# A change to a kernel

A Trainium2 kernel in Tile. Each change is traced through the code before it is run; then its result is given, and at the end why.

## The inputs

From the reference program:

~~~python
kernel_name = 'mk_xattn_ffn_d1_seqx_r4_6fd75a'
~~~

The reference program's inputs, by name, type and shape:

~~~text
x: float32 [1, 2048, 256]
ctx_1024: float32 [1, 1601, 256]
mask_BxS2_bk0: bool [1, 1601]
L0_xattn_ln_x_g: float32 [256]
L0_xattn_ln_x_b: float32 [256]
L0_xattn_ln_l_g: float32 [256]
L0_xattn_ln_l_b: float32 [256]
L0_xattn_q_gamma: float32 [64]
L0_xattn_k_gamma: float32 [64]
L0_xattn_W_q: float32 [256, 256]
L0_xattn_W_kv: float32 [256, 512]
L0_xattn_W_out: float32 [256, 256]
L0_xattn_b_out: float32 [256]
L0_ffn_w1: float32 [1024, 256]
L0_ffn_conv_w: float32 [1024, 1, 3]
L0_ffn_conv_b: float32 [1024]
L0_ffn_w2: float32 [256, 1024]
~~~

## The kernel

This version passes the check below.

~~~python
from contextlib import ExitStack
import concourse.bass as bass
import concourse.tile as tile
from concourse import mybir
from concourse.bass import ts
from concourse.masks import make_identity
from concourse._compat import with_exitstack
F32 = mybir.dt.float32
BF16 = mybir.dt.bfloat16
U8 = mybir.dt.uint8
AF = mybir.ActivationFunctionType
ALU = mybir.AluOpType
AX = mybir.AxisListType
PSUM = bass.MemoryType.PSUM
P = 128
FMAX = 3.4028234663852886e38
MAGIC = 12582912.0
LN_EPS = 1e-5
RMS_EPS = 1e-8
QUANT_EPS = 1e-5
@with_exitstack
def kernel_body(
    ctx: ExitStack,
    tc: tile.TileContext,
    x: bass.AP,
    latent_ctx: bass.AP,
    mask: bass.AP,
    ln_x_g: bass.AP,
    ln_x_b: bass.AP,
    ln_l_g: bass.AP,
    ln_l_b: bass.AP,
    q_gamma: bass.AP,
    k_gamma: bass.AP,
    w_q: bass.AP,
    w_kv: bass.AP,
    w_out: bass.AP,
    b_out: bass.AP,
    w1: bass.AP,
    conv_w: bass.AP,
    conv_b: bass.AP,
    w2: bass.AP,
    out: bass.AP,
):
    nc = tc.nc
    _, NL, D = x.shape
    NX = latent_ctx.shape[1]
    DH = q_gamma.shape[0]
    H = D // DH
    NPAIR = H * DH // P
    ND = D // P
    HID = w1.shape[0]
    NH = HID // P
    NQB = NL // P
    G = 256
    QPG = G // P
    NG = NL // G
    QW = 512
    NU = NL // QW
    NSUB = QW // P
    assert QW == 512 and NSUB * D == NPAIR * QW
    assert D == 256 and NPAIR == 2 and NL % 512 == 0
    x_t = x.rearrange("o (n p) d -> p (o n) d", p=P)
    out_t = out.rearrange("o (n p) d -> p (o n) d", p=P)
    NCB = (NX + P - 1) // P
    NLB = NL // P
    NKB = NCB + NLB
    NK = NKB * P
    const = ctx.enter_context(tc.tile_pool(name="const", bufs=1))
    sm = ctx.enter_context(tc.tile_pool(name="sm", bufs=4))
    ident = const.tile([P, P], F32, name="ident")
    make_identity(nc, ident)
    ident16 = const.tile([P, P], BF16, name="ident16")
    nc.vector.tensor_copy(ident16, ident)
    ones = const.tile([P, P], F32, name="ones")
    nc.gpsimd.memset(ones, 1.0)
    ones16 = const.tile([P, P], BF16, name="ones16")
    nc.vector.memset(ones16, 1.0)
    neg_half = const.tile([P, 2 * H], F32, name="neg_half")
    nc.gpsimd.memset(neg_half, -0.5)
    def inverse_root(x, floor, op, rows, shape, gpsimd=nc.gpsimd):
        gpsimd.tensor_scalar(x, x, floor, None, op)
        e = neg_half[:rows, : shape[-1]] if len(shape) == 1 else neg_half[
            :rows, : shape[0] * shape[1]
        ].rearrange("p (a b) -> p a b", a=shape[0])
        gpsimd.tensor_tensor(x, x, e, ALU.pow)
    wo_sb = const.tile([P, ND, D], F32, name="wo_sb")
    bo_sb = const.tile([P, D], F32, name="bo_sb")
    w1T = const.tile([P, ND, HID], BF16, name="w1T")
    w2T = const.tile([P, NH, D], BF16, name="w2T")
    cw_sb = const.tile([P, NH, 3], F32, name="cw_sb")
    cb_sb = const.tile([P, NH], F32, name="cb_sb")
    w_mean = const.tile([P, 2], F32, name="w_mean")
    maskc = const.tile([P, NCB], F32, name="maskc")
    xq_all = const.tile([P, ND, NL + 2], BF16, name="xq_all")
    units1 = const.tile([P, NQB], F32, name="units1")
    for edge in (0, NL + 1):
        nc.gpsimd.memset(xq_all[:, :, edge : edge + 1], 0.0)
    q_un = [const.tile([P, NPAIR * QW], F32, name=f"q_un{g}") for g in range(NU)]
    qT = [t.rearrange("p (j q) -> p j q", j=NPAIR) for t in q_un]
    x1 = [q_un[qb // NSUB].rearrange("p (s d) -> p s d", d=D)[:, qb % NSUB, :] for qb in range(NQB)]
    NC = QW // 32
    sel = const.tile([P, NC], F32, name="sel")
    nc.vector.tensor_copy(sel, ident[:, 0:NC])
    for base in (32, 80, 112):
        nc.vector.tensor_tensor(sel, sel, ident[:, base : base + NC], ALU.add)
    second = const.tile([P, 1], F32, name="second")
    nc.vector.memset(second, 0.0)
    for base in (32, 96):
        nc.vector.memset(second[base : base + 32, :], -1.0)
    att = ExitStack()
    keys = att.enter_context(tc.tile_pool(name="keys", bufs=1))
    kT = keys.tile([P, NPAIR, NK], F32, name="kT")
    v_sb = keys.tile([P, NKB, D], F32, name="v_sb")
    if NX % P:
        nc.gpsimd.memset(kT[:, :, NX : NCB * P], 0.0)
        nc.gpsimd.memset(v_sb[:, NCB - 1, :], 0.0)
    ring = att.enter_context(tc.tile_pool(name="ring", bufs=NCB + 1))
    mxp = att.enter_context(tc.tile_pool(name="mxp", bufs=1))
    ps_1 = ctx.enter_context(tc.tile_pool(name="ps_1", bufs=1, space=PSUM))
    ps_b = att.enter_context(tc.tile_pool(name="ps_b", bufs=3, space=PSUM))
    ps_o = att.enter_context(tc.tile_pool(name="ps_o", bufs=1, space=PSUM))
    def big(name):
        return ps_b.tile([P, 2, 512], F32, tag="big", name=name)
    def bank(name, shape, dtype=F32):
        return ps_1.tile(shape, dtype, tag="bank", name=name)
    def halves(hh):
        return slice(hh * DH, (hh + 1) * DH)
    class InOrder:
        def __init__(self, engine):
            self.engine = engine
        def __getattr__(self, name):
            def call(*args, **kwargs):
                return tc.keep_in_program_order(getattr(self.engine, name)(*args, **kwargs))
            return call
    tensor, vector = InOrder(nc.tensor), InOrder(nc.vector)
    scalar, gpsimd = InOrder(nc.scalar), InOrder(nc.gpsimd)
    units = [(g, pr) for g in range(NU) for pr in range(NPAIR)]
    mxs, staged = {}, {}
    def raw_scores(u, j, st, start=True, tensor=tensor):
        g, pr = units[u]
        for hh in range(2):
            tensor.matmul(
                st[:, hh, :], kT[halves(hh), pr, ts(j, P)], qT[g][halves(hh), pr, :],
                start=start, stop=True,
            )
    def look_ahead(u, j):
        free = u == 0
        if u not in mxs:
            mxs[u] = mxp.tile([P, 2, NC, NKB], F32, tag="mxs", name="mxs")
        st = big("sa")
        raw_scores(u, j, st, tensor=nc.tensor if free else tensor)
        yield
        if j < NCB:
            sg = ring.tile([P, 2, QW], F32, tag="sg", name="sg")
            (nc.scalar if free else scalar).activation(
                sg, st, AF.Identity, bias=maskc[:, j : j + 1]
            )
            staged[u, j] = st = sg
        yield
        (nc.vector if free else vector).tensor_reduce(
            mxs[u][:, :, :, j], st.rearrange("p h (c i) -> p h c i", i=32), AX.X, ALU.max,
            apply_transpose=True,
        )
        yield
    with tc.tile_pool(name="pro", bufs=1, side="right") as pro, tc.tile_pool(
        name="pw", bufs=2, side="right"
    ) as pw:
        groups = [(True, a, 4, P) for a in range(0, NL, 512)]
        for a in range(0, NX, 512):
            n = min(512, NX - a)
            groups.append((False, a, n // P, P) if n >= P else (False, a, 1, n))
        order = [0] + list(range(NL // 512, len(groups))) + list(range(1, NL // 512))
        groups = [groups[i] for i in order]
        toks = {}
        def load(i):
            latent, t0, nb, rows = groups[i]
            t = pw.tile([P, 4, D], F32, tag="tok", name="tok", bufs=3)
            if latent:
                nc.sync.dma_start(t, x_t[:, t0 // P : t0 // P + 4, :])
            else:
                nc.sync.dma_start(
                    t[:rows, :nb, :],
                    latent_ctx[0, t0 : t0 + nb * rows, :].rearrange("(b p) d -> p b d", p=rows),
                )
            toks[i] = t
        load(0)
        load(1)
        def column(name, src):
            t = pro.tile([P, ND], F32, name=name)
            nc.scalar.dma_start(t, src.rearrange("(c p) -> p c", p=P))
            return t
        def head_column(name, src):
            t = pro.tile([P, 1], F32, name=name)
            for i in range(P // DH):
                nc.scalar.dma_start(t[i * DH : (i + 1) * DH, :], src.rearrange("(d o) -> d o", o=1))
            return t
        lg, lb = column("lg", ln_l_g), column("lb", ln_l_b)
        wkv_sb = pro.tile([P, ND, 2 * D], F32, name="wkv_sb")
        nc.scalar.dma_start(wkv_sb, w_kv.rearrange("(c p) o -> p c o", p=P))
        wq_sb = pro.tile([P, ND, D], F32, name="wq_sb")
        nc.scalar.dma_start(wq_sb, w_q.rearrange("(c p) o -> p c o", p=P))
        kg, qg = head_column("kg", k_gamma), head_column("qg", q_gamma)
        xg, xb = column("xg", ln_x_g), column("xb", ln_x_b)
        mask8c = pro.tile([P, NCB], U8, name="mask8c")
        nc.gpsimd.memset(mask8c, 0)
        full = NX // P
        nc.scalar.dma_start(mask8c[:, :full], mask[0, : full * P].rearrange("(j p) -> p j", p=P))
        if NX % P:
            nc.scalar.dma_start(
                mask8c[: NX % P, full : full + 1], mask[0, full * P :].rearrange("(p o) -> p o", o=1)
            )
        nc.sync.dma_start(wo_sb, w_out.rearrange("(c p) o -> p c o", p=P))
        nc.sync.dma_start(bo_sb, b_out.rearrange("(o d) -> o d", o=1).to_broadcast([P, D]))
        nc.sync.dma_start(cw_sb, conv_w.rearrange("(c p) o k -> p c (o k)", p=P))
        nc.sync.dma_start(cb_sb, conv_b.rearrange("(c p) -> p c", p=P))
        def normalize(i):
            latent, _, nb, rows = groups[i]
            t = toks[i]
            st = pw.tile([P, 4, 6], F32, tag="st", name="st")
            mv = pw.tile([P, 4, 2], F32, tag="mv", name="mv")
            rs = pw.tile([P, 4], F32, tag="rs", name="rs")
            for b in range(nb):
                nc.vector.bn_stats(st[:rows, b, :], t[:rows, b, :])
                nc.vector.bn_aggr(mv[:rows, b, :], st[:rows, b, :])
            r, v = rs[:rows, :nb], mv[:rows, :nb, 1]
            if latent:
                nc.vector.tensor_scalar(r, v, 1.0 + LN_EPS, None, ALU.mult)
                inverse_root(r, LN_EPS * LN_EPS, ALU.add, rows, (nb,))
            else:
                nc.vector.tensor_copy(r, v)
                inverse_root(r, LN_EPS, ALU.add, rows, (nb,))
            for b in range(nb):
                nc.vector.tensor_scalar(
                    t[:rows, b, :], t[:rows, b, :], mv[:rows, b, 0:1], rs[:rows, b : b + 1],
                    ALU.subtract, ALU.mult,
                )
        feats = {}
        def to_features(i):
            latent, _, nb, rows = groups[i]
            g, b_ = (lg, lb) if latent else (xg, xb)
            n = nb * rows
            t = toks.pop(i)
            feats[i] = pw.tile([P, ND, 512], F32, tag="feat", name="feat")
            tp = big("tp")
            for c in range(ND):
                for b in range(nb):
                    nc.tensor.transpose(
                        tp[:, c, b * rows : (b + 1) * rows], t[:rows, b, ts(c, P)],
                        ident[:rows, :rows],
                    )
                nc.scalar.activation(
                    feats[i][:, c, :n], tp[:, c, :n], AF.Identity,
                    bias=b_[:, c : c + 1], scale=g[:, c : c + 1],
                )
        later = []
        def head_norm(src, nb, rows, gamma, dst, then):
            raw = pw.tile([P, 2, D], F32, tag="raw", name="raw", bufs=4)
            sq = pw.tile([P, 2, D], F32, tag="sq", name="sq")
            ss = pw.tile([P, 2, H], F32, tag="ss", name="ss", bufs=4)
            nc.scalar.activation(sq[:rows, :nb, :], src, AF.Square, scale=DH ** -0.5)
            nc.scalar.copy(raw[:rows, :nb, :], src)
            nc.vector.tensor_reduce(
                ss[:rows, :nb, :], sq[:rows, :nb, :].rearrange("p b (h d) -> p b h d", d=DH),
                AX.X, ALU.add,
            )
            s = ss[:rows, :nb, :]
            inverse_root(s, RMS_EPS * RMS_EPS, ALU.max, rows, (nb, H))
            def finish():
                nn = pw.tile([P, 2, D], F32, tag="nn", name="nn")
                nc.vector.tensor_tensor(
                    nn[:rows, :nb, :].rearrange("p b (h d) -> p b h d", d=DH),
                    raw[:rows, :nb, :].rearrange("p b (h d) -> p b h d", d=DH),
                    s.unsqueeze(3).to_broadcast([rows, nb, H, DH]), ALU.mult,
                )
                tp = ps_o.tile([P, NPAIR, 2 * P], F32, tag="ot", name="tph")
                for b in range(nb):
                    for j in range(NPAIR):
                        nc.tensor.transpose(
                            tp[:, j, b * rows : (b + 1) * rows], nn[:rows, b, ts(j, P)],
                            ident[:rows, :rows],
                        )
                nc.scalar.activation(dst, tp[:, :, : nb * rows], AF.Copy, scale=gamma)
                then()
            later.append(finish)
        ready = []
        def project_kv(j, nb, rows, feat, c0):
            kv = big("kv")
            for b in range(nb):
                for c in range(ND):
                    nc.tensor.matmul(
                        kv[:rows, b, :], feat[:, c, c0 + b * rows : c0 + (b + 1) * rows],
                        wkv_sb[:, c, :], start=(c == 0), stop=(c == ND - 1),
                    )
            nc.scalar.copy(v_sb[:rows, j : j + nb, :], kv[:rows, :nb, D:])
            head_norm(
                kv[:rows, :nb, :D], nb, rows, kg, kT[:, :, j * P : j * P + nb * rows],
                lambda: ready.extend(range(j, j + nb)),
            )
        def project_q(qb, feat, c0):
            qp = bank("qp", [P, 2, D])
            for b in range(2):
                for c in range(ND):
                    nc.tensor.matmul(
                        qp[:, b, :], feat[:, c, c0 + b * P : c0 + (b + 1) * P], wq_sb[:, c, :],
                        start=(c == 0), stop=(c == ND - 1),
                    )
            g, s = divmod(qb, NSUB)
            head_norm(qp, 2, P, qg, qT[g][:, :, s * P : (s + 2) * P], lambda: None)
        def parts(i):
            latent, t0, nb, rows = groups[i]
            feat = feats.pop(i)
            if latent:
                for b in range(0, nb, 2):
                    yield lambda b=b: project_q(t0 // P + b, feat, b * P)
            for b in range(0, nb, 2):
                n = min(2, nb - b)
                j = t0 // P + b + (NCB if latent else 0)
                yield lambda j=j, n=n, b=b: project_kv(j, n, rows, feat, b * P)
        normalize(0)
        nc.vector.tensor_scalar(qg, qg, DH ** -0.5, None, ALU.mult)
        to_features(0)
        normalize(1)
        nc.vector.tensor_scalar(maskc, mask8c, FMAX, -FMAX, ALU.mult, ALU.add)
        for i in range(len(groups)):
            if i + 2 < len(groups):
                load(i + 2)
            for n, part in enumerate(parts(i)):
                part()
                if n == 0 and i + 1 < len(groups):
                    to_features(i + 1)
                    if i + 2 < len(groups):
                        normalize(i + 2)
                if len(later) > 2:
                    later.pop(0)()
                for _ in range(min(2, len(ready))):
                    list(look_ahead(0, ready.pop(0)))
        while later or ready:
            if later:
                later.pop(0)()
            if ready:
                list(look_ahead(0, ready.pop(0)))
    plan = {}
    def at(k, call, first=False):
        calls = plan.setdefault(k, [])
        calls.insert(0 if first else len(calls), call)
    def quant_scales(amax, n, vector=nc.vector):
        vector.tensor_scalar(amax, amax, QUANT_EPS, None, ALU.max)
        sc = sm.tile([P, QPG], F32, tag="qsc", name="qsc")
        vector.reciprocal(sc[:, :n], amax)
        vector.tensor_scalar(sc[:, :n], sc[:, :n], 127.0, None, ALU.mult)
        return sc
    def product_units(amax, i):
        vector.tensor_scalar(amax, amax, w_mean[:, i : i + 1], 1.0 / 127.0, ALU.mult, ALU.mult)
    def as_rows(cols, n):
        cm = sm.tile([P, QPG, P], F32, tag="cm", name="cm", bufs=2)
        for i in range(n):
            gpsimd.tensor_scalar(cm[:, i, :], ones, cols[:, i : i + 1], None, ALU.mult)
        return cm
    def repeat_rows(tp, cm):
        for i in range(QPG):
            tensor.transpose(tp[:, i, :], cm[:, i, :], ident)
    wk = ctx.enter_context(tc.tile_pool(name="wk", bufs=1, side="right"))
    ptp = ctx.enter_context(tc.tile_pool(name="ptp", bufs=5, side="right"))
    acp = ctx.enter_context(tc.tile_pool(name="acp", bufs=2, side="right"))
    with att:
        shifts = {}
        def column_maxima(u):
            m1 = sm.tile([P, 2 * NC], F32, tag="m1", name="m1", bufs=2)
            vector.tensor_reduce(
                m1, mxs.pop(u).rearrange("p h c j -> p (h c) j"), AX.X, ALU.max
            )
            m4 = sm.tile([P, 4, 2 * NC], F32, tag="m4", name="m4", bufs=2)
            vector.tensor_copy(m4, m1.unsqueeze(1).to_broadcast([P, 4, 2 * NC]))
            return m4
        def transpose_maxima(m4):
            tp = big("tpm")[:, 0, :P]
            tensor.transpose(tp, m4.rearrange("p a b -> p (a b)"), ident)
            return tp
        def row_maxima(tp):
            nm = sm.tile([P, 32], F32, tag="nm", name="nm", bufs=2)
            vector.tensor_reduce(
                nm, tp.rearrange("p (a i) -> p i a", a=4), AX.X, ALU.max, negate=True
            )
            hi = sm.tile([P, 32], BF16, tag="hi", name="hi", bufs=2)
            scalar.copy(hi, nm)
            return nm, hi
        def place_maxima(nm, hi):
            val = sm.tile([P, 32], F32, tag="val", name="val", bufs=2)
            vector.scalar_tensor_tensor(val, hi, second, nm, ALU.mult, ALU.add)
            rows = wk.tile([P, NC, 32], BF16, tag="rows", name="rows", bufs=2)
            vector.tensor_tensor(
                rows, val.unsqueeze(1).to_broadcast([P, NC, 32]),
                sel.unsqueeze(2).to_broadcast([P, NC, 32]), ALU.mult,
            )
            return rows.rearrange("p c i -> p (c i)")
        def shift(st, rows, stop):
            for hh in range(2):
                tensor.matmul(
                    st[:, hh, :], ones16[halves(hh), :], rows[halves(hh), :], start=True, stop=stop
                )
        def spread_shift(u, rows):
            st = big("sh")
            shift(st, rows, True)
            nb = wk.tile([P, 2, QW], F32, tag="nb", name="nb")
            scalar.copy(nb, st)
            shifts[u] = (rows, nb)
        def subtract(u, j):
            gpsimd.tensor_tensor(staged[u, j], staged[u, j], shifts[u][1], ALU.add)
        def again(u, j):
            st = big("st")
            shift(st, shifts[u][0], False)
            raw_scores(u, j, st, start=False)
            staged[u, j] = st
        def exponential(u, j):
            pt = ptp.tile([P, 2, QW], F32, tag="pt", name="pt")
            scalar.activation(pt, staged.pop((u, j)), AF.Exp)
            return pt
        def attend(u, j, pt, ot, first, last):
            g, pr = units[u]
            for hh in range(2):
                h = 2 * pr + hh
                tensor.matmul(
                    ot[halves(hh), :], v_sb[:, j, h * DH : (h + 1) * DH], pt[:, hh, :],
                    start=first, stop=last,
                )
        def by_vector(u, b, n):
            if b == NB - 1:
                return n == 1
            return n == 1 and (b % 3 == 1 or (u == len(units) - 1 and b > 0))
        def add_up(u, b, n, pt, sums):
            acc = sums[n % 2]
            if by_vector(u, b, n):
                vector.tensor_tensor(acc, acc, pt, ALU.add)
            elif b == NB - 1:
                gpsimd.tensor_tensor(acc, acc, pt, ALU.add)
            elif b == 0:
                gpsimd.dma_start(acc, pt)
            else:
                gpsimd.dma_start(acc, pt, accum_op=ALU.add)
        def finish_unit(k, ot, sums, dst):
            vector.tensor_copy(dst, ot)
            box = {}
            acc, acd = sums
            def join():
                gpsimd.tensor_tensor(acc, acc, acd, ALU.add)
            def denominators():
                box["dn"] = bank("dn", [P, QW])
                for hh in range(2):
                    tensor.matmul(
                        box["dn"][halves(hh), :], ones[:, :DH], acc[:, hh, :],
                        start=True, stop=True,
                    )
            def divide():
                vector.reciprocal(box["dn"], box["dn"])
                vector.tensor_tensor(dst, dst, box["dn"], ALU.mult)
            for n, call in ((0, join), (1, denominators), (2, divide)):
                at(k + n, call)
        def finish_block(k, qb, oT, sub):
            box = {}
            def project_out():
                box["po"] = bank("po", [P, D])
                for c in range(ND):
                    tensor.matmul(
                        box["po"], oT[:, c, ts(sub, P)], wo_sb[:, c, :],
                        start=(c == 0), stop=(c == ND - 1),
                    )
            def residual():
                vector.tensor_tensor(x1[qb], box["po"], x1[qb], ALU.add)
                st = sm.tile([P, 6], F32, tag="st3", name="st3")
                box["mv"] = sm.tile([P, 2], F32, tag="mv3", name="mv3")
                vector.bn_stats(st, x1[qb])
                vector.bn_aggr(box["mv"], st)
            def inverse_deviation():
                inverse_root(box["mv"][:, 1:2], LN_EPS, ALU.add, P, (1,), gpsimd)
            def normalize():
                box["y"] = wk.tile([P, D], F32, tag="y", name="y")
                vector.tensor_scalar(
                    box["y"], x1[qb], box["mv"][:, 0:1], box["mv"][:, 1:2], ALU.subtract, ALU.mult
                )
                vector.tensor_reduce(
                    units1[:, qb : qb + 1], box["y"], AX.X, ALU.max, apply_absolute_value=True
                )
                box["sc"] = quant_scales(units1[:, qb : qb + 1], 1, vector)
            def quantize():
                vector.tensor_scalar(box["y"], box["y"], box["sc"][:, 0:1], None, ALU.mult)
                box["yq"] = wk.tile([P, D], BF16, tag="yq", name="yq", bufs=2)
                vector.tensor_scalar(box["yq"], box["y"], MAGIC, -MAGIC, ALU.add, ALU.add)
            def transpose():
                box["tp"] = bank("tpq", [P, ND, P], BF16)
                for c in range(ND):
                    tensor.transpose(box["tp"][:, c, :], box["yq"][:, ts(c, P)], ident16)
            def spread():
                t0 = 1 + qb * P
                scalar.copy(xq_all[:, :, t0 : t0 + P], box["tp"])
            def bias():
                gpsimd.tensor_tensor(x1[qb], x1[qb], bo_sb, ALU.add)
            for n, call in (
                (-1, bias), (0, project_out), (1, residual), (1, inverse_deviation), (2, normalize),
                (3, quantize), (3, transpose), (4, spread),
            ):
                at(k + n, call, call in (residual, spread))
        def quantize_weight(src, i):
            w_sb, box = [], {}
            def load():
                for k in range(2):
                    t = ring.tile([P, 2 * QW], F32, tag="sg", name="w_sb")
                    nc.sync.dma_start(t.rearrange("p (a d) -> p a d", d=src.shape[2]), src[:, k])
                    w_sb.append(t)
            def sums():
                box["part"] = sm.tile([P, 2], F32, tag="part", name="part")
                for k in range(2):
                    vector.tensor_reduce(
                        box["part"][:, k : k + 1], w_sb[k], AX.X, ALU.add,
                        apply_absolute_value=True,
                    )
            def total():
                box["tot"] = bank("tot", [P, 1])
                for k in range(2):
                    tensor.matmul(
                        box["tot"], ones, box["part"][:, k : k + 1], start=(k == 0), stop=(k == 1)
                    )
            def mean():
                wm = w_mean[:, i : i + 1]
                vector.tensor_scalar(
                    wm, box["tot"], 1.0 / (D * HID), QUANT_EPS, ALU.mult, ALU.max
                )
                box["wr"] = sm.tile([P, 1], F32, tag="wr", name="wr")
                vector.reciprocal(box["wr"], wm)
                box["wi"] = ring.tile([P, 4 * QW], BF16, tag="sg", name="wi")
            def part(k):
                f = w_sb[k]
                vector.tensor_scalar(f, f, box["wr"], MAGIC, ALU.mult, ALU.add)
                vector.tensor_scalar(f, f, MAGIC + 1.0, MAGIC - 1.0, ALU.min, ALU.max)
                vector.tensor_scalar(box["wi"][:, ts(k, 2 * QW)], f, -MAGIC, None, ALU.add)
            return box, load, [sums, total, mean, lambda: part(0), lambda: part(1)]
        def transpose_w1(box, c):
            wi = box["wi"].rearrange("p (a d) -> p a d", a=NH)
            tp = bank("tw1", [P, HID], BF16)
            for a in range(NH):
                tensor.transpose(tp[:, ts(a, P)], wi[:, a, ts(c, P)], ident16)
            scalar.copy(w1T[:, c, :], tp)
        def transpose_w2(box, hf):
            wi = box["wi"].rearrange("p (a d) -> p a d", a=ND)
            tp = bank("tw2", [P, NH // 2, D], BF16)
            for i in range(NH // 2):
                for a in range(ND):
                    tensor.transpose(
                        tp[:, i, ts(a, P)], wi[:, a, ts(hf * (NH // 2) + i, P)], ident16
                    )
            scalar.copy(w2T[:, ts(hf, NH // 2), :], tp)
        def weight_tasks(k):
            box1, load1, rest1 = quantize_weight(w1.rearrange("(k a p) d -> p k a d", p=P, k=2), 0)
            box2, load2, rest2 = quantize_weight(w2.rearrange("(k a p) d -> p k a d", p=P, k=2), 1)
            calls = [load1, load2, *rest1[:2], *rest2[:1], rest1[2], rest2[1], *rest1[3:], *rest2[2:]]
            calls += [lambda c=c: transpose_w1(box1, c) for c in range(ND)]
            calls += [lambda c=c: transpose_w2(box2, c) for c in range(2)]
            for n, call in enumerate(calls):
                at(k + n // 2, call)
        assert NKB == 29 and NCB == 13
        beats = [[NCB + i, i] for i in range(NCB)] + [list(range(2 * NCB, NKB))]
        NB = len(beats)
        AHEAD = NCB - 2
        early = [[0, 1, 2]] + [[i + 2] for i in range(1, AHEAD)]
        latents = iter(range(NCB, NKB))
        for i in range(1, AHEAD):
            early[i] += [next(latents) for _ in range(1 if i in (2, 5, 7, 10) else 2)]
        assert next(latents, None) is None
        pts = {}
        def unit_beat(k):
            u, b = divmod(k, NB)
            return (u, b, beats[b]) if u < len(units) else (u, b, [])
        def subtract_all(k):
            u, _, blocks = unit_beat(k)
            for j in blocks:
                if j < NCB:
                    subtract(u, j)
        spread_shift(0, place_maxima(*row_maxima(transpose_maxima(column_maxima(0)))))
        subtract_all(0)
        subtract_all(1)
        for j in beats[0]:
            if j >= NCB:
                again(0, j)
            pts[0, j] = exponential(0, j)
        oT = mx = ot = sums = None
        for k in range(len(units) * NB):
            u, b, blocks = unit_beat(k)
            v, _, following = unit_beat(k + 1)
            g, pr = units[u]
            ahead = u + 1 < len(units)
            if b == 0:
                if pr == 0:
                    oT = wk.tile([P, NPAIR, QW], F32, tag="oT", name="oT")
                ot = ps_o.tile([P, QW], F32, tag="ot", name="ot")
                sums = [acp.tile([P, 2, QW], F32, tag=t, name=t) for t in ("acc", "acd")]
                if not ahead:
                    weight_tasks(k + 4)
            pieces = plan.pop(k, [])
            for n, j in enumerate(blocks):
                if not by_vector(u, b, n):
                    add_up(u, b, n, pts[u, j], sums)
            if ahead and b == AHEAD:
                mx = column_maxima(u + 1)
            for j in following:
                if j < NCB:
                    pts[v, j] = exponential(v, j)
            looks = [look_ahead(u + 1, j) for j in early[b]] if ahead and b < AHEAD else []
            for n in range(max(1, len(looks))):
                for part in looks[n : n + 1]:
                    list(part)
                if n == 0:
                    for j in following:
                        if j >= NCB:
                            again(v, j)
                            pts[v, j] = exponential(v, j)
            if ahead and b == AHEAD + 1:
                spread_shift(u + 1, mx)
            for call in pieces:
                call()
            for n, j in enumerate(blocks):
                attend(u, j, pts[u, j], ot, (b, n) == (0, 0), (b, n) == (NB - 1, len(blocks) - 1))
            for n, j in enumerate(blocks):
                if by_vector(u, b, n):
                    add_up(u, b, n, pts[u, j], sums)
                del pts[u, j]
            if ahead and b == AHEAD:
                mx = place_maxima(*row_maxima(transpose_maxima(mx)))
            subtract_all(k + 2)
            if b == NB - 1:
                finish_unit(k + 1, ot, sums, oT[:, pr, :])
                if pr == NPAIR - 1:
                    nc.sync.dma_start(
                        q_un[g].rearrange("p (s d) -> p s d", d=D), x_t[:, ts(g, NSUB), :]
                    )
                    for sub in range(NSUB):
                        finish_block(k + 5 + 2 * sub, g * NSUB + sub, oT, sub)
    fp = ctx.enter_context(tc.tile_pool(name="fp", bufs=2))
    ps_h = ctx.enter_context(tc.tile_pool(name="ps_h", bufs=2, space=PSUM))
    ps_f = ctx.enter_context(tc.tile_pool(name="ps_f", bufs=2, space=PSUM))
    ps_y = ctx.enter_context(tc.tile_pool(name="ps_y", bufs=1, space=PSUM))
    ib_all = fp.tile([P, NL + 2], F32, name="ib_all", bufs=1)
    for edge in (0, NL + 1):
        nc.gpsimd.memset(ib_all[:, edge : edge + 1], 0.0)
    NP = NH // 2
    groups_ = [{} for _ in range(NG)]
    chunk = {}
    def small(name):
        return ps_f.tile([P, QPG, P], F32, tag="small", name=name)
    def unit_rows(g):
        cols = units1[:, g * QPG : (g + 1) * QPG]
        product_units(cols, 0)
        groups_[g]["cm"] = as_rows(cols, QPG)
    def unit_spread(g):
        tb = small("tpu")
        repeat_rows(tb, groups_[g].pop("cm"))
        scalar.copy(ib_all[:, 1 + g * G : 1 + (g + 1) * G], tb.rearrange("p i t -> p (i t)"))
    def hidden(s):
        g, c = s // NP, s % NP * 2
        ph = ps_h.tile([P, 2, 512], F32, tag="ph", name="ph")
        for j in range(2):
            for k in range(ND):
                tensor.matmul(
                    ph[:, j, : G + 2], w1T[:, k, ts(c + j, P)],
                    xq_all[:, k, g * G : g * G + G + 2], start=(k == 0), stop=(k == ND - 1),
                )
        chunk[s] = {"ph": ph}
    def dequantize(s):
        t0 = s // NP * G
        h = fp.tile([P, 2, G + 2], F32, tag="h", name="h", bufs=3)
        vector.tensor_tensor(
            h, chunk[s].pop("ph")[:, :, : G + 2],
            ib_all[:, t0 : t0 + G + 2].unsqueeze(1).to_broadcast([P, 2, G + 2]), ALU.mult,
        )
        chunk[s]["h"] = h
    def taps(s):
        g, c = s // NP, s % NP * 2
        if c == 0:
            groups_[g]["t"] = fp.tile([P, NH, G], F32, tag="t", name="t", bufs=3)
        t, h = groups_[g]["t"], chunk[s]["h"]
        side = fp.tile([P, 2, G], F32, tag="side", name="side", bufs=3)
        for j in range(2):
            scalar.activation(
                t[:, c + j, :], h[:, j, 1 : G + 1], AF.Identity,
                bias=cb_sb[:, c + j : c + j + 1], scale=cw_sb[:, c + j, 1:2],
            )
            scalar.activation(side[:, j, :], h[:, j, 0:G], AF.Copy, scale=cw_sb[:, c + j, 0:1])
        chunk[s]["side"] = side
    def last_tap(s):
        g, c = s // NP, s % NP * 2
        t, h, side = groups_[g]["t"], chunk[s]["h"], chunk[s]["side"]
        for j in range(2):
            vector.scalar_tensor_tensor(
                t[:, c + j, :], h[:, j, 2 : G + 2], cw_sb[:, c + j, 2:3], t[:, c + j, :],
                ALU.mult, ALU.add,
            )
        gpsimd.tensor_tensor(side, side, t[:, c : c + 2, :], ALU.add)
    def silu(s):
        g, c = s // NP, s % NP * 2
        scalar.activation(groups_[g]["t"][:, c : c + 2, :], chunk.pop(s)["side"], AF.Silu)
    def magnitudes(g):
        b = groups_[g]
        b["m"] = fp.tile([P, G], F32, tag="m", name="m")
        vector.tensor_reduce(
            b["m"], b["t"].rearrange("p c t -> p t c"), AX.X, ALU.max, apply_absolute_value=True
        )
    def columns(g):
        b = groups_[g]
        b["tp"] = small("tpa")
        for i in range(QPG):
            tensor.transpose(b["tp"][:, i, :], b["m"][:, ts(i, P)], ident)
    def scales(g):
        b = groups_[g]
        b["unit"] = sm.tile([P, QPG], F32, tag="am2", name="am2")
        vector.tensor_reduce(b["unit"], b.pop("tp"), AX.X, ALU.max)
        sc = quant_scales(b["unit"], QPG, vector)
        b["cm"] = as_rows(sc, QPG)
        product_units(b["unit"], 1)
    def scales_spread(g):
        b = groups_[g]
        b["tb"] = small("tpb")
        repeat_rows(b["tb"], b.pop("cm"))
    def rounding(g, c):
        b = groups_[g]
        half = b["t"][:, ts(c, NH // 2), :]
        vector.tensor_tensor(
            half, half,
            b["tb"].rearrange("p i t -> p (i t)").unsqueeze(1).to_broadcast([P, NH // 2, G]),
            ALU.mult,
        )
        if c == 0:
            b["hq"] = fp.tile([P, NH, G], BF16, tag="hq", name="hq")
        vector.tensor_scalar(
            b["hq"][:, ts(c, NH // 2), :], half, MAGIC, -MAGIC, ALU.add, ALU.add
        )
    def product(g):
        b = groups_[g]
        b["py"] = ps_y.tile([P, QPG, D], F32, tag="py", name="py")
        for i in range(QPG):
            for c in range(NH):
                tensor.matmul(
                    b["py"][:, i, :], b["hq"][:, c, ts(i, P)], w2T[:, c, :],
                    start=(c == 0), stop=(c == NH - 1),
                )
    def residual_out(g):
        b = groups_[g]
        for i in range(QPG):
            qb = g * QPG + i
            res = fp.tile([P, D], F32, tag="res", name="res", bufs=3)
            vector.scalar_tensor_tensor(
                res, b["py"][:, i, :], b["unit"][:, i : i + 1], x1[qb], ALU.mult, ALU.add
            )
            nc.sync.dma_start(out_t[:, qb, :], res)
    later_pieces = {
        6: (magnitudes,), 7: (columns, scales),
        8: (scales_spread, lambda g: rounding(g, 0)), 9: (lambda g: rounding(g, 1),),
        10: (product,), 11: (residual_out,),
    }
    last = NG * NP
    def slot(s):
        if s == 0:
            unit_spread(0)
            unit_spread(1)
            hidden(0)
        if 0 <= s - 2 < last:
            silu(s - 2)
        if s < last:
            dequantize(s)
            taps(s)
        if s % NP == 3 and s // NP + 2 < NG:
            unit_rows(s // NP + 2)
        if 0 <= s - 1 < last:
            last_tap(s - 1)
        for g in range(NG):
            for call in later_pieces.get(s - g * NP, ()):
                call(g)
            if g > 1 and s == (g - 2) * NP + 3:
                unit_spread(g)
        if s + 1 < last:
            hidden(s + 1)
    unit_rows(0)
    unit_rows(1)
    for s in range(last + NP + 4):
        for call in plan.pop(len(units) * NB + s, []):
            call()
        slot(s)
    assert not plan
_INS = [
    'x', 'ctx_1024', 'mask_BxS2_bk0',
    'L0_xattn_ln_x_g', 'L0_xattn_ln_x_b', 'L0_xattn_ln_l_g', 'L0_xattn_ln_l_b',
    'L0_xattn_q_gamma', 'L0_xattn_k_gamma', 'L0_xattn_W_q', 'L0_xattn_W_kv', 'L0_xattn_W_out',
    'L0_xattn_b_out', 'L0_ffn_w1', 'L0_ffn_conv_w', 'L0_ffn_conv_b', 'L0_ffn_w2',
]
_OUTS = [((1, 2048, 256), 'float32')]
def kernel(**inputs):
    import numpy as _np
    import concourse.bacc as _bacc
    import concourse.tile as _tile
    from concourse import mybir as _mybir
    from concourse.bass_utils import run_bass_kernel_spmd as _run
    nc = _bacc.Bacc("TRN2", target_bir_lowering=False, num_devices=1)
    arrays, args = {}, []
    for name in _INS:
        a = _np.ascontiguousarray(inputs[name])
        arrays[f"in_{name}_dram"] = a
        args.append(nc.dram_tensor(f"in_{name}_dram", a.shape, _mybir.dt.from_np(a.dtype), kind="ExternalInput").ap())
    for i, (shape, dtype) in enumerate(_OUTS):
        dt = _mybir.dt.from_np(_np.dtype(dtype))
        args.append(nc.dram_tensor(f"out_{i}_dram", shape, dt, kind="ExternalOutput").ap())
    with _tile.TileContext(nc) as tc:
        kernel_body(tc, *args)
    r = _run(nc, [arrays], core_ids=[0])
    got = tuple(r.results[0][f"out_{i}_dram"] for i in range(len(_OUTS)))
    return got[0]
~~~

## The check

Each version is built for the chip and then run in the instruction-level simulator with its race detector on. The run must end, and the outputs must be finite and agree with the reference within bounds. A version can fail by a data race, a semaphore race, a deadlock, NaN or inf, wrong values, a read of memory that it has not written, or a refusal by the build. The simulator fills memory that was never written with NaN and refuses most reads of bytes that still belong to an earlier tile. Tile gives a tile its slot at its first write; tiles of one tag take their slots in the order in which the code first writes them, while other ready work may be reordered; a deadlock over slots is found when the kernel is built. The race detector takes semaphore waits and drains, with what follows from them, as order. Queue order serves between TensorE's matmuls and transposes, except in the row-tile case below; on another engine it does not order a compute instruction's write after an earlier compute instruction's read, whatever the distance. It also counts as data races, when nothing orders them, two engines on one PSUM bank and 32-partition quadrant, reads included; two matmuls from different row tiles of one tiling mode into one bank and quadrant; and two Pool instructions in which different Q7 cores both read or both write the same 16 partitions, the cores being counted from each operand's start partition. A wait on an engine's compute instruction covers its earlier compute instructions. Most reads of SBUF or PSUM bytes last written under another tensor's name are refused, padding included.

## Change 1, to the kernel above

~~~diff
--- before.py
+++ after.py
@@ -340,9 +340,9 @@
             if ready:
                 list(look_ahead(0, ready.pop(0)))
     plan = {}
-    def at(k, call, first=False):
-        calls = plan.setdefault(k, [])
-        calls.insert(0 if first else len(calls), call)
+    MID, END = 0, 1
+    def at(k, call, when):
+        plan.setdefault((k, when), []).append(call)
     def quant_scales(amax, n, vector=nc.vector):
         vector.tensor_scalar(amax, amax, QUANT_EPS, None, ALU.max)
         sc = sm.tile([P, QPG], F32, tag="qsc", name="qsc")
@@ -373,19 +373,20 @@
             vector.tensor_copy(m4, m1.unsqueeze(1).to_broadcast([P, 4, 2 * NC]))
             return m4
         def transpose_maxima(m4):
-            tp = big("tpm")[:, 0, :P]
-            tensor.transpose(tp, m4.rearrange("p a b -> p (a b)"), ident)
+            tp = big("tpm")
+            tensor.transpose(tp[:, 0, :P], m4.rearrange("p a b -> p (a b)"), ident)
             return tp
         def row_maxima(tp):
             nm = sm.tile([P, 32], F32, tag="nm", name="nm", bufs=2)
-            vector.tensor_reduce(
-                nm, tp.rearrange("p (a i) -> p i a", a=4), AX.X, ALU.max, negate=True
-            )
             hi = sm.tile([P, 32], BF16, tag="hi", name="hi", bufs=2)
-            scalar.copy(hi, nm)
-            return nm, hi
-        def place_maxima(nm, hi):
-            val = sm.tile([P, 32], F32, tag="val", name="val", bufs=2)
+            for dst in (hi, nm):
+                vector.tensor_reduce(
+                    dst, tp[:, 0, :P].rearrange("p (a i) -> p i a", a=4), AX.X, ALU.max,
+                    negate=True,
+                )
+            return tp, nm, hi
+        def place_maxima(tp, nm, hi):
+            val = tp[:, 1, :32]
             vector.scalar_tensor_tensor(val, hi, second, nm, ALU.mult, ALU.add)
             rows = wk.tile([P, NC, 32], BF16, tag="rows", name="rows", bufs=2)
             vector.tensor_tensor(
@@ -404,8 +405,8 @@
             nb = wk.tile([P, 2, QW], F32, tag="nb", name="nb")
             scalar.copy(nb, st)
             shifts[u] = (rows, nb)
-        def subtract(u, j):
-            gpsimd.tensor_tensor(staged[u, j], staged[u, j], shifts[u][1], ALU.add)
+        def subtract(u, j, eng):
+            eng.tensor_tensor(staged[u, j], staged[u, j], shifts[u][1], ALU.add)
         def again(u, j):
             st = big("st")
             shift(st, shifts[u][0], False)
@@ -423,26 +424,31 @@
                     ot[halves(hh), :], v_sb[:, j, h * DH : (h + 1) * DH], pt[:, hh, :],
                     start=first, stop=last,
                 )
-        def by_vector(u, b, n):
-            if b == NB - 1:
-                return n == 1
-            return n == 1 and (b % 3 == 1 or (u == len(units) - 1 and b > 0))
-        def add_up(u, b, n, pt, sums):
-            acc = sums[n % 2]
-            if by_vector(u, b, n):
-                vector.tensor_tensor(acc, acc, pt, ALU.add)
+        def add_up(u, b, n, pt, sums, by_vector):
+            acc, acd, acv = sums
+            if by_vector != (n == 1 and (b % 3 == 0 or b == NB - 1 or u == len(units) - 1)):
+                return
+            if by_vector:
+                if b == 0:
+                    vector.tensor_copy(acv, pt)
+                else:
+                    vector.tensor_tensor(acv, acv, pt, ALU.add)
             elif b == NB - 1:
                 gpsimd.tensor_tensor(acc, acc, pt, ALU.add)
-            elif b == 0:
-                gpsimd.dma_start(acc, pt)
             else:
-                gpsimd.dma_start(acc, pt, accum_op=ALU.add)
-        def finish_unit(k, ot, sums, dst):
+                dst = acd if n else acc
+                if b == n:
+                    gpsimd.dma_start(dst, pt)
+                else:
+                    gpsimd.dma_start(dst, pt, accum_op=ALU.add)
+        def finish_unit(k, ot, sums, dst, only_two):
             vector.tensor_copy(dst, ot)
             box = {}
-            acc, acd = sums
+            acc, acd, acv = sums
             def join():
-                gpsimd.tensor_tensor(acc, acc, acd, ALU.add)
+                vector.tensor_tensor(acc, acc, acv, ALU.add)
+                if not only_two:
+                    vector.tensor_tensor(acc, acc, acd, ALU.add)
             def denominators():
                 box["dn"] = bank("dn", [P, QW])
                 for hh in range(2):
@@ -453,8 +459,9 @@
             def divide():
                 vector.reciprocal(box["dn"], box["dn"])
                 vector.tensor_tensor(dst, dst, box["dn"], ALU.mult)
-            for n, call in ((0, join), (1, denominators), (2, divide)):
-                at(k + n, call)
+            at(k, join, END)
+            at(k + 1, denominators, MID)
+            at(k + 1, divide, END)
         def finish_block(k, qb, oT, sub):
             box = {}
             def project_out():
@@ -495,16 +502,16 @@
             def bias():
                 gpsimd.tensor_tensor(x1[qb], x1[qb], bo_sb, ALU.add)
             for n, call in (
-                (-1, bias), (0, project_out), (1, residual), (1, inverse_deviation), (2, normalize),
-                (3, quantize), (3, transpose), (4, spread),
+                (-1, bias), (0, project_out), (0, residual), (1, inverse_deviation), (2, normalize),
+                (2, quantize), (3, transpose), (3, spread),
             ):
-                at(k + n, call, call in (residual, spread))
+                at(k + n, call, MID if call in (project_out, transpose) else END)
         def quantize_weight(src, i):
             w_sb, box = [], {}
             def load():
                 for k in range(2):
                     t = ring.tile([P, 2 * QW], F32, tag="sg", name="w_sb")
-                    nc.sync.dma_start(t.rearrange("p (a d) -> p a d", d=src.shape[2]), src[:, k])
+                    scalar.dma_start(t.rearrange("p (a d) -> p a d", d=src.shape[2]), src[:, k])
                     w_sb.append(t)
             def sums():
                 box["part"] = sm.tile([P, 2], F32, tag="part", name="part")
@@ -555,28 +562,28 @@
             calls += [lambda c=c: transpose_w1(box1, c) for c in range(ND)]
             calls += [lambda c=c: transpose_w2(box2, c) for c in range(2)]
             for n, call in enumerate(calls):
-                at(k + n // 2, call)
+                at(k + n // 2, call, END)
         assert NKB == 29 and NCB == 13
         beats = [[NCB + i, i] for i in range(NCB)] + [list(range(2 * NCB, NKB))]
         NB = len(beats)
         AHEAD = NCB - 2
-        early = [[0, 1, 2]] + [[i + 2] for i in range(1, AHEAD)]
+        early = [[0, 1, 2]]
         latents = iter(range(NCB, NKB))
         for i in range(1, AHEAD):
-            early[i] += [next(latents) for _ in range(1 if i in (2, 5, 7, 10) else 2)]
+            early.append([next(latents) for _ in range(1 if i in (2, 5, 7, 10) else 2)] + [i + 2])
         assert next(latents, None) is None
         pts = {}
         def unit_beat(k):
             u, b = divmod(k, NB)
             return (u, b, beats[b]) if u < len(units) else (u, b, [])
-        def subtract_all(k):
+        def subtract_all(k, eng):
             u, _, blocks = unit_beat(k)
             for j in blocks:
                 if j < NCB:
-                    subtract(u, j)
+                    subtract(u, j, eng)
         spread_shift(0, place_maxima(*row_maxima(transpose_maxima(column_maxima(0)))))
-        subtract_all(0)
-        subtract_all(1)
+        subtract_all(0, vector)
+        subtract_all(1, vector)
         for j in beats[0]:
             if j >= NCB:
                 again(0, j)
@@ -591,18 +598,15 @@
                 if pr == 0:
                     oT = wk.tile([P, NPAIR, QW], F32, tag="oT", name="oT")
                 ot = ps_o.tile([P, QW], F32, tag="ot", name="ot")
-                sums = [acp.tile([P, 2, QW], F32, tag=t, name=t) for t in ("acc", "acd")]
+                sums = [acp.tile([P, 2, QW], F32, tag="acc", name="acc", bufs=2), None, None]
                 if not ahead:
                     weight_tasks(k + 4)
-            pieces = plan.pop(k, [])
+            if b < NB - 2:
+                subtract_all(k + 2, gpsimd)
             for n, j in enumerate(blocks):
-                if not by_vector(u, b, n):
-                    add_up(u, b, n, pts[u, j], sums)
+                add_up(u, b, n, pts[u, j], sums, False)
             if ahead and b == AHEAD:
                 mx = column_maxima(u + 1)
-            for j in following:
-                if j < NCB:
-                    pts[v, j] = exponential(v, j)
             looks = [look_ahead(u + 1, j) for j in early[b]] if ahead and b < AHEAD else []
             for n in range(max(1, len(looks))):
                 for part in looks[n : n + 1]:
@@ -612,21 +616,30 @@
                         if j >= NCB:
                             again(v, j)
                             pts[v, j] = exponential(v, j)
+                    for j in following:
+                        if j < NCB:
+                            pts[v, j] = exponential(v, j)
             if ahead and b == AHEAD + 1:
                 spread_shift(u + 1, mx)
-            for call in pieces:
+            for call in plan.pop((k, MID), []):
                 call()
             for n, j in enumerate(blocks):
                 attend(u, j, pts[u, j], ot, (b, n) == (0, 0), (b, n) == (NB - 1, len(blocks) - 1))
+            for call in plan.pop((k, END), []):
+                call()
+            if b == 0:
+                sums[1:] = [
+                    acp.tile([P, 2, QW], F32, tag=t, name=t, bufs=1) for t in ("acd", "acv")
+                ]
             for n, j in enumerate(blocks):
-                if by_vector(u, b, n):
-                    add_up(u, b, n, pts[u, j], sums)
+                add_up(u, b, n, pts[u, j], sums, True)
                 del pts[u, j]
             if ahead and b == AHEAD:
                 mx = place_maxima(*row_maxima(transpose_maxima(mx)))
-            subtract_all(k + 2)
+            if b >= NB - 2:
+                subtract_all(k + 2, vector)
             if b == NB - 1:
-                finish_unit(k + 1, ot, sums, oT[:, pr, :])
+                finish_unit(k + 1, ot, sums, oT[:, pr, :], not ahead)
                 if pr == NPAIR - 1:
                     nc.sync.dma_start(
                         q_un[g].rearrange("p (s d) -> p s d", d=D), x_t[:, ts(g, NSUB), :]
@@ -672,36 +685,36 @@
         )
         chunk[s]["h"] = h
     def taps(s):
-        g, c = s // NP, s % NP * 2
-        if c == 0:
-            groups_[g]["t"] = fp.tile([P, NH, G], F32, tag="t", name="t", bufs=3)
-        t, h = groups_[g]["t"], chunk[s]["h"]
-        side = fp.tile([P, 2, G], F32, tag="side", name="side", bufs=3)
+        c = s % NP * 2
+        h = chunk[s]["h"]
+        pre = fp.tile([P, 2, G], F32, tag="pre", name="pre", bufs=3)
+        side = fp.tile([P, 3, G], F32, tag="side", name="side", bufs=2)
         for j in range(2):
             scalar.activation(
-                t[:, c + j, :], h[:, j, 1 : G + 1], AF.Identity,
+                pre[:, j, :], h[:, j, 1 : G + 1], AF.Identity,
                 bias=cb_sb[:, c + j : c + j + 1], scale=cw_sb[:, c + j, 1:2],
             )
             scalar.activation(side[:, j, :], h[:, j, 0:G], AF.Copy, scale=cw_sb[:, c + j, 0:1])
-        chunk[s]["side"] = side
+        scalar.activation(side[:, 2, :], h[:, 1, 2 : G + 2], AF.Copy, scale=cw_sb[:, c + 1, 2:3])
+        chunk[s].update(pre=pre, side=side)
     def last_tap(s):
-        g, c = s // NP, s % NP * 2
-        t, h, side = groups_[g]["t"], chunk[s]["h"], chunk[s]["side"]
-        for j in range(2):
-            vector.scalar_tensor_tensor(
-                t[:, c + j, :], h[:, j, 2 : G + 2], cw_sb[:, c + j, 2:3], t[:, c + j, :],
-                ALU.mult, ALU.add,
-            )
-        gpsimd.tensor_tensor(side, side, t[:, c : c + 2, :], ALU.add)
+        c = s % NP * 2
+        h, pre, side = chunk[s]["h"], chunk[s]["pre"], chunk[s]["side"]
+        gpsimd.tensor_tensor(side[:, 1, :], side[:, 1, :], side[:, 2, :], ALU.add)
+        vector.scalar_tensor_tensor(
+            pre[:, 0, :], h[:, 0, 2 : G + 2], cw_sb[:, c, 2:3], pre[:, 0, :], ALU.mult, ALU.add
+        )
+        gpsimd.tensor_tensor(pre, pre, side[:, 0:2, :], ALU.add)
     def silu(s):
         g, c = s // NP, s % NP * 2
-        scalar.activation(groups_[g]["t"][:, c : c + 2, :], chunk.pop(s)["side"], AF.Silu)
+        if c == 0:
+            groups_[g]["t"] = fp.tile([P, G, NH], F32, tag="t", name="t", bufs=3)
+        t = groups_[g]["t"][:, :, c : c + 2]
+        scalar.activation(t.rearrange("p t c -> p c t"), chunk.pop(s)["pre"], AF.Silu)
     def magnitudes(g):
         b = groups_[g]
         b["m"] = fp.tile([P, G], F32, tag="m", name="m")
-        vector.tensor_reduce(
-            b["m"], b["t"].rearrange("p c t -> p t c"), AX.X, ALU.max, apply_absolute_value=True
-        )
+        vector.tensor_reduce(b["m"], b["t"], AX.X, ALU.max, apply_absolute_value=True)
     def columns(g):
         b = groups_[g]
         b["tp"] = small("tpa")
@@ -718,26 +731,22 @@
         b = groups_[g]
         b["tb"] = small("tpb")
         repeat_rows(b["tb"], b.pop("cm"))
-    def rounding(g, c):
+    def rounding(g, i):
         b = groups_[g]
-        half = b["t"][:, ts(c, NH // 2), :]
+        part = b["t"][:, ts(i, P), :]
         vector.tensor_tensor(
-            half, half,
-            b["tb"].rearrange("p i t -> p (i t)").unsqueeze(1).to_broadcast([P, NH // 2, G]),
-            ALU.mult,
+            part, part, b["tb"][:, i, :].unsqueeze(2).to_broadcast([P, P, NH]), ALU.mult
         )
-        if c == 0:
-            b["hq"] = fp.tile([P, NH, G], BF16, tag="hq", name="hq")
-        vector.tensor_scalar(
-            b["hq"][:, ts(c, NH // 2), :], half, MAGIC, -MAGIC, ALU.add, ALU.add
-        )
+        if i == 0:
+            b["hq"] = fp.tile([P, G, NH], BF16, tag="hq", name="hq")
+        vector.tensor_scalar(b["hq"][:, ts(i, P), :], part, MAGIC, -MAGIC, ALU.add, ALU.add)
     def product(g):
         b = groups_[g]
         b["py"] = ps_y.tile([P, QPG, D], F32, tag="py", name="py")
         for i in range(QPG):
             for c in range(NH):
                 tensor.matmul(
-                    b["py"][:, i, :], b["hq"][:, c, ts(i, P)], w2T[:, c, :],
+                    b["py"][:, i, :], b["hq"][:, ts(i, P), c], w2T[:, c, :],
                     start=(c == 0), stop=(c == NH - 1),
                 )
     def residual_out(g):
@@ -779,9 +788,11 @@
     unit_rows(0)
     unit_rows(1)
     for s in range(last + NP + 4):
-        for call in plan.pop(len(units) * NB + s, []):
+        for call in plan.pop((len(units) * NB + s, MID), []):
             call()
         slot(s)
+        for call in plan.pop((len(units) * NB + s, END), []):
+            call()
     assert not plan
 _INS = [
     'x', 'ctx_1024', 'mask_BxS2_bk0',
~~~

### Trace

1. The hunks, in the diff's order.
- `at` keys `plan` by `(k, when)`.
- `transpose_maxima`, `row_maxima` and `place_maxima`: `hi` comes from its own reduce, and `val` moves to bank 1 of the "big" PSUM tile `tpm`.
- `subtract` takes an engine.
- `add_up` and `finish_unit`: three sums, `acc` (2 slots), `acd` and `acv` (1 slot each).
- `finish_unit`, `finish_block` and the weight tasks move to MID or END; the weight load goes to the scalar queue.
- `early` lists latents first; the beat loop is reordered.
- FFN: new tag "pre", `side` becomes [P,3,G] with 2 slots, `t` and `hq` become [P,G,NH], and `rounding` goes by token block.
- The tail loop pops MID, runs the slot, then pops END.

2. Maxima. TensorE writes `tp[:, 0, :P]`; two VectorE reduces read it into `hi` (bf16, SBUF) and `nm` (fp32). Are the values kept? The old `hi` was bf16 of `nm`. Rounding the negated maximum once gives the same number. `val = hi*second + nm` is `nm` where `second` is 0 and the remainder where it is -1, as before.

3. Is `val` in PSUM legal? It is an fp32 VectorE write; its inputs `hi`, `second` and `nm` lie in SBUF. The product then reads one PSUM tensor, `val`, with `sel` from SBUF. The Trainium skill forbids only a second PSUM tensor input and narrow PSUM writes. Bytes `[:, 1, :32]` are written before they are read, under the same tile. The bf16 reduce output is in SBUF with op max, so nothing is summed at low precision. Whether the builder objects to a bf16 max is not stated in the Trainium skill; this remains a small risk. The tile is live only inside one nested call chain, so it holds one of three slots with no other "big" request between.

4. Sums, with 8 units and NB = 14. At b=0, n=0: `b == n`, so a plain DMA writes `acc`. At b=0, n=1: 0%3==0, so the False pass returns and the later pass copies `pt` to `acv`; `sums[1:]` is set before that. At b=1, n=0: accumulate to `acc`. At b=1, n=1: 1%3 is 1, so `b == n` and `acd` is initialised. At b=2, n=1 it accumulates; at b=3, n=1 `acv` adds. At b=13: n=0 and n=2 go to `acc` on Pool, n=1 to `acv`. All 29 blocks are counted once. In unit 7 every n=1 goes to `acv`; `acd` is never written, and `only_two = not ahead` is true, so it is never read.

5. Can the single slots of `acd` and `acv` deadlock? `join` for unit u sits at (k+1, END), which is beat 0 of u+1. END calls run before `sums[1:]` is made, before `tensor_copy(acv, pt)`, and before the `acd` DMA of beat 1. Readers precede the next writer in code order. `acc` is read by `denominators` at beat 1 MID while the next `acc` is live: two slots suffice. `join` waits for Pool's beat-13 adds, which wait on nothing later. Closed.

6. Ring "sg", 14 slots. At beat 0 of unit u>0, `staged` j=1..12 are live, 12 slots. Look 0 takes the 13th, then `exponential(v, 1)` frees one, and looks 1 and 2 bring it to 14. Does beat 1 need a fifteenth? `early[1]` is [13, 14, 3]: look 13 takes no ring slot, then `exponential` of j=2 frees one, then look 3 takes it: 14. Every later list starts with a latent, up to i=10 with [28, 12]. Latents number 6*2+4 = 16 = 29-13, so the assertion holds.

7. Subtractions. Beat b<12 subtracts j=b+2 on Pool and exponentiates j=b+1, subtracted one beat before. At b=11, k+2 holds [26,27,28], none below 13. At b=12, after `spread_shift(u+1)`, VectorE subtracts j=0 of u+1, and at b=13 j=1. Exponential 0 is at beat 13 and exponential 1 at the next beat 0. Both follow. The preloop covers unit 0 in the same way. At b=12 and b=13 of unit 7 the block list at k+2 is empty.

8. Tag "pt", 5 slots. Beat 12 has 2 live and 3 following; beat 13 has 3 live and 2 following. Both total 5, and earlier beats total 4. The first-write order is latent first, the same order in ScalarE's program. Closed.

9. Tag "bank", one slot. From unit end k: `dn` at +2 (MID write, END read); `po` at +5, 7, 9, 11; `tpq` at +8, 10, 12, 14. No two share a beat, and each is read in the END of its own beat. Weight tasks start at 102: `tot` is written at 103 and read at 104, the second written at 105 and read at 106, then `tw1` at 108 and `tw2` at 109. The `dn` of unit 6 is at 99, and blocks of unit 5 end at 97. No crossing.

10. Weight loads at 102 END on the scalar queue: j=0..5 of unit 7 have been exponentiated, so 7 ring slots are free and 4 are asked for. Their prior readers come earlier on ScalarE, so no cycle. `wi` takes two more, 6 in all.

11. Block stages. `bias` at K-1 END, `project_out` K MID, `residual` K END, `inverse_deviation` K+1, `normalize` then `quantize` K+2 END, `transpose` K+3 MID, `spread` K+3 END. Each producer precedes its reader. `oT` is divided at +2 and read from +5 to +11; its slot is rewritten at +14. For the last unit (k=111), block 15 is spread at 125, slot 13. Group 5 needs block 12's first token through `hidden(20)` at slot 19; block 12 is spread at 119. `unit_rows(6)` at slot 19 also follows.

12. FFN taps. Channel c: `pre` has the middle tap and bias, VectorE adds the third tap, and `side[:,0]` the first. Channel c+1: `side[:,1] += side[:,2]` brings the third tap, then `pre += side[:,0:2]`. Sums are complete. `pre` lives slots s to s+2, where `silu(s-2)` precedes `taps(s)`: 3 slots are enough. `side` is used in s and s+1: `taps(s+2)` follows `last_tap(s)`, so two suffice. Pool operands all start at partition 0, so cores keep to their own partitions.

13. `t` is now first written by `silu`. NH is 8 (each weight half is 1024 = 4*256), NP is 4. Silus for group g fill c=0,2,4,6 in slots 4g+2..4g+5; `magnitudes` reads all of it at 4g+6. Both views are [P,2,256] in the activation. The last read is at 4g+9, and the fourth tile starts at 4g+14. The innermost reduction is over NH, as intended.

14. `rounding`: `part` is [P,128,8], the scale `tb[:, i, :]` is broadcast over NH, a single PSUM input. `hq[:, ts(i,P), c]` is a [P,128] stationary with step 8 elements, inside the -1,023 to 1,024 range given for fast weight load. Token block and channel match `w2T[:, c, :]`. Both halves are written by slot 4g+9, before `product` at 4g+10.

15. Space: `acp` stays at 16384 bytes; "pre" and the new `side` add 6144 bytes to `fp`, opened after keys and the 57344-byte ring are freed. PSUM stays at 8 banks. The last slot index is 39 = 28+11, so all pieces run, and `plan` empties by s=13.

16. Weighing: no fault was found. The riskiest new access is the one-slot `acv` rewritten at beat 0; it closes on `plan.pop((k, END), [])` running `join` before `sums[1:]` is made. What remains is a possible build objection to the bf16 reduce. The forecast is a pass.

Verdict before the run: it passes the check (chance of passing: 85 in 100).

### Result

The version passed the check. It also gave the right result on a Trainium2 chip.

## Why change 1 passed

A near version deadlocked:

~~~text
DeadlockException: Deadlock detected!
Tile sg_1101 (needed by I-1102, InstActivation from kernel.py::133) is waiting for a slot of tag 'sg' (without tag= or offset=, a tile's tag is its name) of pool 'ring' (bufs=14); all of that tag's slots are held by sg_1082, sg_1095, sg_456, sg_484, sg_490, sg_544, sg_550, sg_578, sg_584, sg_642, sg_648, sg_707, sg_713, sg_738.
Tile sa_1129 (needed by I-1130, InstMatmult from kernel.py::133) is waiting for a slot of tag 'big' of pool 'ps_b' (bufs=3); all of that tag's slots are held by sa_1098, sa_1116, st_1122.
If the tiles on a line above must be live at the same time, raise bufs= for their tag or give some of them another tag.
[cut]
~~~

From that version to this one:

~~~diff
--- before.py
+++ after.py
@@ -568,8 +568,8 @@
         NB = len(beats)
         AHEAD = NCB - 2
-        early = [[0, 1, 2]] + [[i + 2] for i in range(1, AHEAD)]
+        early = [[0, 1, 2]]
         latents = iter(range(NCB, NKB))
         for i in range(1, AHEAD):
-            early[i] += [next(latents) for _ in range(1 if i in (2, 5, 7, 10) else 2)]
+            early.append([next(latents) for _ in range(1 if i in (2, 5, 7, 10) else 2)] + [i + 2])
         assert next(latents, None) is None
         pts = {}
@@ -617,7 +617,7 @@
                             again(v, j)
                             pts[v, j] = exponential(v, j)
-            for j in following:
-                if j < NCB:
-                    pts[v, j] = exponential(v, j)
+                    for j in following:
+                        if j < NCB:
+                            pts[v, j] = exponential(v, j)
             if ahead and b == AHEAD + 1:
                 spread_shift(u + 1, mx)
~~~

The tightest place is tag "sg", with 14 slots (`bufs=NCB + 1`). As unit 0 begins beat 0, its blocks 1 to 12 hold 12 slots. The looks at blocks 0, 1 and 2 of the next unit need three more, and 12 + 3 = 15.

In the passing version the exponential of block 1 follows the first look, inside `if n == 0`. The count runs 13, 12, 13, 14.

The near version issued `pts[v, j] = exponential(v, j)` for staged blocks after all the looks. ScalarE keeps program order there, so the third look's activation waited for a slot that only a later exponential frees. The message has `sg_1101` waiting on 14 held slots: likely 12 staged blocks plus two looks, `sg_1082` and `sg_1095`. The full "big" tag is likely a consequence.

The order of `early` matters too. Beat 1 opens with 14 held. `[13, 14, 3]` starts with a latent block, which takes no ring slot; the exponential of block 2 frees one before look 3. With `[3, 13, 14]`, look 3 would ask for a fifteenth; that order with the moved exponential was not run.

The in-order rule comes from `keep_in_program_order` in the code; the slot limit comes from the message.

The trace in hindsight. The forecast was right. Step 6 decided it: it counted 12 live slots, 14 after the three looks of beat 0, and 14 again in beat 1. Its words "unit u>0" leave out unit 0, where the same count holds and where the near version likely stopped.

Step 3 is false in "forbids only a second PSUM tensor input and narrow PSUM writes": the Trainium skill also rules out operands off their element alignment and two engines on one PSUM bank and quadrant. `val` is fp32 at the start of bank 1, so its conclusion stands.

The result settles the doubt of step 3: the build accepts the bf16 max reduce. The chip result also bears out `val` in PSUM.

To carry over. When a change reorders requests for slots and the in-order instructions that free them, count the tag's live tiles at every request of the fullest beats, the first unit included, and check that the freeing instruction is issued before the request that would exceed `bufs`.
